# A change to a kernel

A Trainium2 kernel in raw Bass. Each change is traced through the code before it is run; then its result is given, and at the end why.

## The inputs

From the reference program:

~~~python
kernel_name = 'mk_decoder_preln_d1_seqx_r8_ea71b9'
~~~

The reference program's inputs, by name, type and shape:

~~~text
x: float32 [16, 128, 256]
fside_S2_0: float32 [128]
ctx_2048: float32 [16, 128, 256]
L0_attn_Wq: float32 [256, 256]
L0_attn_bq: float32 [256]
L0_attn_Wk: float32 [256, 256]
L0_attn_bk: float32 [256]
L0_attn_Wv: float32 [256, 256]
L0_attn_bv: float32 [256]
L0_attn_Wo: float32 [256, 256]
L0_attn_bo: float32 [256]
L0_xattn_k: float32 [16, 256]
L0_ffn_gate_w: float32 [16, 256]
L0_ffn_expert_gate_up: float32 [16, 352, 256]
L0_ffn_expert_down: float32 [16, 256, 176]
L0_ffn_shared_gate_up: float32 [1408, 256]
L0_ffn_shared_down: float32 [256, 704]
L0_ffn_shared_gate_vec: float32 [1, 256]
~~~

## The kernel

This version passes the check below. Parts that the changes do not touch are left out, as marked.

~~~python
from contextlib import ExitStack
import numpy as np
import concourse.bass as bass
from concourse import mybir
ALU = mybir.AluOpType
ACT = mybir.ActivationFunctionType
F32 = mybir.dt.float32
F16 = mybir.dt.float16
BF16 = mybir.dt.bfloat16
X = mybir.AxisListType.X
P = 128
E = 256
KC = E // P
HEADS, HD = 16, 16
GROUPS, SIDE = 16, 8
EXPERTS, TOP, INTER, SHARED = 16, 4, 176, 704
CHUNK = 512
# ... lines 18 to 21 left out
UNITS = KC + DT * E // UNIT
RING = 4
WS = 64.0
# ... lines 25 to 31 stand in the diff
def tiles(c):
    return [min(P, width(c) - t) for t in range(0, width(c), P)]
def segments(c):
    bounds = [(0, SHARED, EXPERTS)] + [(SHARED + e * INTER, SHARED + (e + 1) * INTER, e) for e in range(EXPERTS)]
    at, end = c * CHUNK, c * CHUNK + width(c)
# ... lines 37 to 39 left out
        self.b, self.half, self.par = b, half, par
def numbered(b):
    return Row(b, b // 2, b % 2)
class Signal:
    def __init__(self, sem, per):
        self.sem, self.per = sem, per
    def value(self, row, k=None, back=0):
        k = self.per if k is None else k
        return row.b * self.per + (k - back * self.per)
    def wait(self, eng, row, k=None, back=0):
        if isinstance(row.b, int) and row.b < back:
# ... lines 51 to 57 stand in the diff
        def sb(name, shape, dt=F32):
            return stack.enter_context(nc.sbuf_tensor(name, shape, dt))
        def sem(name):
            return stack.enter_context(nc.semaphore(name))
        def signal(name, per=1):
            return Signal(sem(name), per)
        wa = [sb(f"w_attn_{n}", [P, KC, AW], F16) for n in ("hi", "lo")]
# ... lines 65 to 84 stand in the diff
        var = [sb(f"ln_var{n}", [P, 1]) for n in range(3)]
        rstd = [sb(f"ln_rstd{n}", [P, 1]) for n in range(3)]
# ... lines 87 to 96 stand in the diff
        pT = [sb(f"probs_t_{n}", [P, 4, 4, P], F16) for n in ("hi", "lo")]
        mx = sb("row_neg_max", [P, 4, 4])
# ... lines 99 to 105 stand in the diff
        z = scratch[:, 2048:3072]
        sk1, sk2, o2, o2f = (scratch[:, n:n + E].rearrange("p (c n) -> p c n", c=KC)
                             for n in range(3072, 4096, E))
        kvh = [sb(f"kv_{n}", [P, KC, GROUPS, SIDE * SIDE], F16) for n in ("hi", "lo")]
        sks = sb("skip_sum", [P, KC, GROUPS])
        skc = sb("skip_out", [P, KC, P])
        places = stage[:].rearrange("p r n -> p (r n)")
        late = iter(np.cumsum([0, E, E, CHUNK, CHUNK, CHUNK, CHUNK]).tolist())
        def take(n, dt=F32):
            at = next(late)
# ... lines 116 to 135 left out
        def bank(name):
            return stack.enter_context(nc.psum_tensor(name, [P, 512], F32))
        pg, pu, ph, pacc = bank("ps_gate"), bank("ps_up"), bank("ps_inner_t"), bank("ps_out")
        pf = stack.enter_context(nc.psum_tensor("ps_front", [P, 4, 512], F32))
# ... lines 140 to 144 left out
        s_c = [sem(f"ctx_loaded{i}") for i in range(2)]
# ... lines 146 to 149 left out
        s_once = sem("constants_set")
# ... lines 151 to 155 left out
        xb_ready = signal("x_plus_bias_ready")
# ... lines 157 to 173 stand in the diff
        probs_T = signal("probs_transposed", 4)
# ... lines 175 to 178 left out
        o_ready = signal("attn_out_ready")
# ... lines 180 to 187 stand in the diff
        sk_mul = signal("skip_multiplied", 2)
# ... lines 189 to 191 left out
        gated = signal("conv_gated", 4)
        gsum = signal("conv_summed", 4)
        o2_ready = signal("conv_out_ready")
# ... lines 195 to 219 left out
        ring = lambda g: pf[:, g, :]
        def products(first, last):
            terms = ((0, 0), (0, 1), (1, 0))
            return [(a, b, first and n == 0, last and n == 2) for n, (a, b) in enumerate(terms)]
        ATT, MIX, MOE = 0, 1, 2
        def step(eng, att, mix, moe, prev, pieces, gate, turn, up, down, finish, fill=None):
            rows = (att, mix, moe)
# ... lines 227 to 248 left out
        def steps(eng, *fns, prepare=None):
# ... lines 250 to 265 left out
            turn, down, finish = fns[2], fns[4], fns[5]
# ... lines 267 to 273 stand in the diff
                return wgu[half][:, c, n].rearrange("p s n -> p (s n)")
            return wd[half][:, c].rearrange("p t n -> p (t n)")
        def wait_apart(eng, *waits):
            values = [v if isinstance(v, int) else eng.to_reg(v) for _, v in waits]
            eng.wait_ge(s_const, NCONST)
            for (semaphore, _), value in zip(waits, values):
                eng.wait_ge(semaphore, value)
# ... lines 281 to 283 left out
        def _(sp):
            def load_x(row):
                if not (isinstance(row.b, int) and row.b < 2):
                    wait_apart(sp, (normed[0].sem, normed[0].value(row, back=2)),
                               (xb_ready.sem, xb_ready.value(row, back=2)))
# ... lines 289 to 303 stand in the diff
            sp.dma_start(stage_a[:, AW:KC * AW], w_attn[:, AW:KC * AW]).then_inc(s_wa[1], 16)
# ... lines 305 to 307 left out
            for u in range(NC * UNITS):
                if u == RING:
                    sp.wait_ge(s_wa_lo, KC)
                    sp.dma_start(scratch[:], toep).then_inc(s_toep, 16)
# ... lines 312 to 335 left out
        def _(pe):
            def t_norm(pe, row):
                normed[0].wait(pe, row)
                lhs_lo.wait(pe, row, back=1)
                for c in range(KC):
                    last = nc.tensor.transpose(ring(3)[:, c * P:(c + 1) * P], xn[0][:, c * P:(c + 1) * P], id_sb[:])
                last.then_inc(xn_T.sem, 1)
            def project_qk(pe, row):
# ... lines 344 to 385 stand in the diff
                def piece(pe, row):
                    exped.wait(pe, row, g + 1)
                    if g < 2:
                        exped.wait(pe, row, g + 3)
                    else:
                        pT_lo.wait(pe, row, g - 1)
                    for s in range(4):
                        last = nc.tensor.transpose(ring(2 + g % 2)[:, s * P:(s + 1) * P], sm[:, g, s, :], id_sb[:])
                    last.then_inc(probs_T.sem, 1)
                return piece
            def attend(pe, row):
                pT_hi.wait(pe, row)
                pT_lo.wait(pe, row)
# ... lines 399 to 405 stand in the diff
                last.then_inc(av_ready.sem, 1)
# ... lines 407 to 411 left out
            def out_proj(pe, row):
                lhs_hi.wait(pe, row, 2)
                lhs_lo.wait(pe, row, 2)
                for kc in range(KC):
                    for a, b, first, end in products(kc == 0, kc == KC - 1):
# ... lines 417 to 438 stand in the diff
                            pe.wait_ge(s_t_lo, 1)
                    else:
                        gated.wait(pe, row, 2)
                    for h in range(8 * half, 8 * half + 8):
                        to = ring(h // 4 % 2)[:, (h % 4) * P:(h % 4) * P + P]
# ... lines 444 to 457 left out
            def t_norm3(pe, row):
# ... lines 459 to 462 left out
            def router(pe, row):
# ... lines 464 to 506 left out
            def down(pe, row, c):
# ... lines 508 to 511 left out
                for t, n in enumerate(tiles(c)):
                    for a, b, first, end in products(c == 0 and t == 0, c == NC - 1 and t == len(tiles(c)) - 1):
                        last = nc.tensor.matmul(pacc[:, 0:E], hT[a][0:n, t, :], wd[b][0:n, c, t, :],
                                                start=first, stop=end)
# ... lines 516 to 528 stand in the diff
            def lhs_split(n):
                def piece(act, row):
                    (xn_T, o_T)[n].wait(act, row)
                    if n == 0:
                        wo_ready.wait(act, row, back=1)
                    else:
                        v_ready.wait(act, row)
# ... lines 536 to 552 stand in the diff
                nc.scalar.activation(v_sb[0][:, :, 0:HD], v_f[:], ACT.Copy).then_inc(v_hi.sem, 1)
            def exp_probs(g):
                def piece(act, row):
                    maxed.wait(act, row, g + 1)
                    probs_T.wait(act, row, g + 1, back=1)
                    for s in range(4):
                        last = nc.scalar.activation(sm[:, g, s, :], ring(2 + g % 2)[:, s * P:(s + 1) * P],
                                                    ACT.Exp, bias=mx[:, g, s:s + 1])
                    last.then_inc(exped.sem, 1)
                return piece
            def copy_probs(g):
                def piece(act, row):
                    probs_T.wait(act, row, g + 1)
                    av_ready.wait(act, row, back=1)
                    nc.scalar.activation(pT[0][:, g, :, :].rearrange("p s n -> p (s n)"), ring(2 + g % 2),
                                         ACT.Copy).then_inc(pT_hi.sem, 1)
                return piece
            def split_kv(half):
                def piece(act, row):
                    kv_ready.wait(act, row, half + 1)
                    conv_ready.wait(act, row, half + 1, back=1)
                    groups = slice(8 * half, 8 * half + 8)
# ... lines 575 to 587 stand in the diff
                    up_ready.wait(act, row, back=2)
                nc.scalar.activation(xT[row.par][0][:].rearrange("p c n -> p (c n)"), ring(1)[:, 0:E],
                                     ACT.Copy).then_inc(xT_hi.sem, 1)
# ... lines 591 to 619 left out
            for kc in range(KC):
                act.wait_ge(s_wa[kc], 16)
                nc.scalar.activation(wa[0][:, kc, :], stage_a[:, kc * AW:(kc + 1) * AW], ACT.Copy,
                                     scale=WS).then_inc(s_wa_hi, 1)
            def split_toeplitz(act):
                act.wait_ge(s_toep, 16)
                nc.scalar.activation(toep_w[0][:].rearrange("p g c n -> p (g c n)"), scratch[:], ACT.Copy,
                                     scale=WS).then_inc(s_t_hi, 1)
            def prepare(act, u):
                if u == TOEP_AT:
                    split_toeplitz(act)
                c, n = divmod(u, UNITS)
                act.wait_ge(s_stage[u % RING], 16 * (u // RING + 1))
# ... lines 633 to 643 stand in the diff
        def _(dve):
            def norm(n, src_of, ready, used):
                def stats(dve, row):
                    ready(dve, row)
                    nc.vector.bn_stats(st6[n][:], src_of(row)).then_inc(ln_step[n].sem, 1)
                    wait_apart(dve, (ln_step[n].sem, ln_step[n].value(row, 1)))
                    nc.vector.bn_aggr(mv[n][:], st6[n][:]).then_inc(ln_step[n].sem, 1)
                    ln_step[n].wait(dve, row, 2)
                    nc.vector.tensor_scalar(var[n][:], mv[n][:, 1:2], EPS, None, ALU.add)\
                        .then_inc(ln_step[n].sem, 1)
                def result(dve, row):
                    rstd_ready[n].wait(dve, row)
                    used.wait(dve, row, back=1)
                    nc.vector.tensor_scalar(xn[n][:], src_of(row), mv[n][:, 0:1], rstd[n][:],
                                            ALU.subtract, ALU.mult).then_inc(normed[n].sem, 1)
# ... lines 659 to 665 stand in the diff
                    lhs_hi.wait(dve, row, n + 1)
                    nc.vector.tensor_tensor(tT[1][:].rearrange("p c n -> p (c n)"), ring(3)[:, 0:E],
                                            tT[0][:].rearrange("p c n -> p (c n)"), ALU.subtract)\
                        .then_inc(lhs_lo.sem, 1)
                return piece
# ... lines 671 to 677 stand in the diff
                v_hi.wait(dve, row)
                nc.vector.tensor_tensor(v_sb[1][:, :, 0:HD], v_f[:], v_sb[0][:, :, 0:HD], ALU.subtract)\
                    .then_inc(v_lo.sem, 1)
            def split_probs(g):
                def piece(dve, row):
                    pT_hi.wait(dve, row, g + 1)
                    nc.vector.tensor_tensor(pT[1][:, g, :, :].rearrange("p s n -> p (s n)"), ring(2 + g % 2),
# ... lines 685 to 707 stand in the diff
                    nc.vector.tensor_reduce(mx[:, g, :], ring(2 + g % 2).rearrange("p (s n) -> p s n", n=P), X,
                                            ALU.max, negate=True).then_inc(maxed.sem, 1)
                return piece
# ... lines 711 to 726 left out
            def skip_sum(dve, row):
# ... lines 728 to 732 left out
            def gate_conv(half, c):
                def piece(dve, row):
                    k = 2 * half + c
                    conv_ready.wait(dve, row, half + 1)
                    if k > 0:
                        gsum.wait(dve, row, k)
                    else:
                        gsum.wait(dve, row, back=1)
                        o2_ready.wait(dve, row, back=1)
# ... lines 742 to 748 stand in the diff
                    gated.wait(dve, row, k + 1)
                    nc.vector.tensor_reduce(o2[:, c, half * 64:half * 64 + 64],
                                            z[:, k % 2 * 512:k % 2 * 512 + 512].rearrange("p (n i) -> p n i", i=SIDE),
                                            X, ALU.add).then_inc(gsum.sem, 1)
                return piece
            def residual2(dve, row):
                o2_T.wait(dve, row)
                if not (isinstance(row.b, int) and row.b < 2):
                    dve.wait_ge(s_y[row.par], row.half * 16)
                nc.vector.scalar_tensor_tensor(out=x2[row.par][:], in0=ring(0)[:, 0:E], scalar=1.0 / WS, in1=x1[:],
                                               op0=ALU.mult, op1=ALU.add).then_inc(x2_ready.sem, 1)
            def moe_x_lo(dve, row):
# ... lines 761 to 807 left out
            def up(dve, row, c):
# ... lines 809 to 817 left out
                for lo, hi, e in segments(c):
                    last = nc.vector.scalar_tensor_tensor(
# ... lines 820 to 822 left out
            def finish(dve, row):
                down_done.wait(dve, row)
                nc.vector.scalar_tensor_tensor(out=x2[row.par][:], in0=pacc[:, 0:E], scalar=1.0 / WS,
                                               in1=x2[row.par][:], op0=ALU.mult, op1=ALU.add)\
# ... lines 827 to 837 stand in the diff
                dve.wait_ge(s_wa_hi, kc + 1)
                nc.vector.scalar_tensor_tensor(out=wa[1][:, kc, :], in0=stage_a[:, kc * AW:(kc + 1) * AW],
                                               scalar=WS, in1=wa[0][:, kc, :], op0=ALU.mult,
                                               op1=ALU.subtract).then_inc(s_wa_lo, 1)
            def split_toeplitz(dve):
                dve.wait_ge(s_t_hi, 1)
                nc.vector.scalar_tensor_tensor(out=toep_w[1][:].rearrange("p g c n -> p (g c n)"), in0=scratch[:],
                                               scalar=WS, in1=toep_w[0][:].rearrange("p g c n -> p (g c n)"),
                                               op0=ALU.mult, op1=ALU.subtract).then_inc(s_t_lo, 1)
            def prepare(dve, u):
# ... lines 848 to 851 left out
                nc.vector.scalar_tensor_tensor(out=unit_of(1, c, n), in0=stage[:, u % RING], scalar=WS,
                                               in1=unit_of(0, c, n), op0=ALU.mult, op1=ALU.subtract)\
                    .then_inc(s_w_lo, 1)
# ... lines 855 to 869 stand in the diff
        def _(pool):
            def add_bias(pool, row):
# ... lines 872 to 899 stand in the diff
                def piece(pool, row):
                    kv_hi.wait(pool, row, half + 1)
                    groups = slice(8 * half, 8 * half + 8)
                    nc.gpsimd.tensor_tensor(kvh[1][:, :, groups, :], kv[:, :, groups, :], kvh[0][:, :, groups, :],
                                            ALU.subtract).then_inc(kv_lo.sem, 1)
# ... lines 905 to 911 stand in the diff
                                        ALU.mult).then_inc(sk_mul.sem, 1)
            def skip_out(pool, row):
# ... lines 914 to 920 stand in the diff
                gsum.wait(pool, row)
                sk_out.wait(pool, row)
                o2_T.wait(pool, row, back=1)
                nc.gpsimd.tensor_tensor(o2f[:], o2[:], skc[:], ALU.add).then_inc(o2_ready.sem, 1)
            def root(n):
                def piece(pool, row):
                    ln_step[n].wait(pool, row)
                    nc.gpsimd.tensor_tensor(rstd[n][:], var[n][:], minus_half[:], ALU.pow)\
                        .then_inc(rstd_ready[n].sem, 1)
# ... lines 930 to 941 stand in the diff
    exps = -np.arange(0, HD, 2, dtype=np.float32) / np.float32(HD)
# ... lines 943 to 951 stand in the diff
    return {
# ... lines 953 to 966 stand in the diff
    ups = np.concatenate([sgu[SHARED:], egu[:, INTER:].reshape(-1, E)])
    downs = np.concatenate([sd.T, ed.transpose(0, 2, 1).reshape(-1, E)])
# ... lines 969 to 973 left out
    return np.concatenate([gu, dn], axis=1).reshape(NCHUNK * UNITS, P, UNIT)
def toeplitz(k):
# ... lines 976 to 996 stand in the diff
    nc = bacc.Bacc("TRN2", target_bir_lowering=False, num_devices=1)
# ... lines 998 to 1005 left out
~~~

## The check

Each version is built for the chip and then run in the instruction-level simulator with its race detector on. The run must end, and the outputs must be finite and agree with the reference within bounds. A version can fail by a data race, a semaphore race, a deadlock, NaN or inf, wrong values, a read of memory that it has not written, or a refusal by the build. The simulator fills memory that was never written with NaN and refuses most reads of bytes that still belong to an earlier tile. The race detector takes semaphore waits and drains, with what follows from them, as order. Queue order serves between TensorE's matmuls and transposes, except in the row-tile case below; on another engine it does not order a compute instruction's write after an earlier compute instruction's read, whatever the distance. It also counts as data races, when nothing orders them, two engines on one PSUM bank and 32-partition quadrant, reads included; two matmuls from different row tiles of one tiling mode into one bank and quadrant; and two Pool instructions in which different Q7 cores both read or both write the same 16 partitions, the cores being counted from each operand's start partition. A wait on an engine's compute instruction covers its earlier compute instructions. Most reads of SBUF or PSUM bytes last written under another tensor's name are refused, padding included.

## Change 1, to the kernel above

~~~diff
--- before.py
+++ after.py
@@ -25,7 +25,8 @@
 SILU = 0.5 / (WS * WS)
 EPS = 1e-5
 NEG = -1e30
-QK, V0, O0, R0, NR = 8 * P, 8 * P, 8 * P + E, 8 * P + 2 * E, EXPERTS + 1
+V0, O0, R0, NR = 2 * E, 3 * E, 4 * E, EXPERTS + 1
+ROWS = 64
 AW = R0 + 20
 def width(c):
     return min(CHUNK, INNER - c * CHUNK)
@@ -51,7 +52,7 @@
             return
         eng.wait_ge(self.sem, self.value(row, k, back))
 def build(nc, x, ctx_in, w_attn, w_moe, toep, bias_qk, bias_v, bias_o, skip,
-          trig, causal, ident, halves, out):
+          trig, causal, ident, out):
     NB = x.shape[0]
     stack = ExitStack()
     with stack:
@@ -65,20 +66,20 @@
         wgu = [sb(f"w_gate_up_{n}", [P, NCHUNK, KC, 2, CHUNK], F16) for n in ("hi", "lo")]
         wd = [sb(f"w_down_{n}", [P, NCHUNK, DT, E], F16) for n in ("hi", "lo")]
         toep_w = [sb(f"toeplitz_{n}", [P, GROUPS, 2, P], F16) for n in ("hi", "lo")]
-        bqk_sb = sb("bias_qk_sb", [P, 8])
+        bqk_sb = sb("bias_qk_sb", [P, 2 * E])
         bv_sb = sb("bias_v_sb", [P, E])
         bo_sb = sb("bias_o_sb", [P, E])
         skip_sb = sb("skip_sb", [P, P])
         skip64 = sb("skip_scaled_once", [P, P])
-        trig_sb = sb("trig_sb", [P, 2, 2, P])
+        trig_sb = sb("trig_sb", [P, 2, 2, HD])
         causal_sb = sb("causal_sb", [P, P])
         causal_b = sb("causal_bf16", [P, P], BF16)
         id_b = sb("identity_bf16", [P, P], BF16)
         id_sb = sb("identity", [P, P])
-        halves_sb = sb("halves_sb", [P, 2])
+        id_h = sb("identity_fp16", [P, P], F16)
         stage = sb("stage_moe", [P, RING, UNIT])
         x_sb = [sb(f"x_sb{i}", [P, E]) for i in range(2)]
-        c_sb = [sb(f"ctx_sb{i}", [P, E]) for i in range(2)]
+        c_sb = [sb(f"ctx_t_sb{i}", [P, KC, P]) for i in range(2)]
         xb = sb("x_plus_bias", [P, E])
         st6 = [sb(f"ln_stats{n}", [P, 6]) for n in range(3)]
         mv = [sb(f"ln_mean_var{n}", [P, 2]) for n in range(3)]
@@ -87,10 +88,11 @@
         xn = [sb(f"x_norm{n}", [P, E]) for n in range(3)]
         minus_half = sb("minus_half", [P, 1])
         tT = [sb(f"lhs_t_{n}", [P, KC, P], F16) for n in ("hi", "lo")]
-        qkb = sb("qk_biased", [P, 8, P])
-        qk = sb("qk_cos_then_roped", [P, 2, 2, P])
-        rs = sb("rope_sin", [P, 2, 2, P])
-        kmask = sb("k_by_parity", [P, 2, KC, P])
+        qkb = sb("qk_biased", [P, 2, HEADS, HD])
+        qk = sb("qk_cos_then_roped", [P, 2, HEADS, HD])
+        rs = sb("rope_sin", [P, 2, HEADS, HD])
+        terms = [sb(f"{n}_terms", [P, HEADS, ROWS], F16) for n in "qk"]
+        termT = [sb(f"{n}_terms_t", [P, HEADS // 2, P], F16) for n in "qk"]
         v_f = sb("v_biased", [P, HEADS, HD])
         v_sb = [sb(f"v_{n}", [P, HEADS, HD + 1], F16) for n in ("hi", "lo")]
         sm = sb("probs", [P, 4, 4, P])
@@ -99,7 +101,7 @@
         rsum = sb("softmax_recip", [P, HEADS])
         o_sb = sb("attn_out", [P, E])
         x1 = sb("x1", [P, E])
-        vcT = sb("v_ctx_t", [P, 2, KC, P])
+        vT = sb("v_t", [P, KC, P])
         scratch = sb("scratch", [P, 2 * GROUPS * P])
         stage_a = scratch[:, 0:KC * AW]
         kv = scratch[:, 0:2048].rearrange("p (c h n) -> p c h n", c=KC, h=GROUPS)
@@ -157,17 +159,20 @@
         xn_T = signal("xn_transposed")
         lhs_hi = signal("lhs_hi", 2)
         lhs_lo = signal("lhs_lo", 2)
-        q_ready = signal("q_projected")
-        k_ready = signal("k_projected")
+        qk_ready = signal("qk_projected")
         v_ready = signal("v_projected")
-        qk_biased = signal("qk_biased", 2)
+        qk_biased = signal("qk_biased")
         v_done = signal("v_done")
         v_hi = signal("v_hi")
         v_lo = signal("v_lo")
-        cos_done = signal("cos_done", 2)
-        sin_done = signal("sin_done", 2)
-        roped = signal("roped", 2)
-        k_masked = signal("k_masked")
+        cos_done = signal("cos_done")
+        sin_done = signal("sin_done")
+        roped = signal("roped")
+        term_hi = signal("qk_term_hi", 2)
+        term_lo = signal("qk_term_lo", 2)
+        terms_T = signal("qk_transposed", 2)
+        qT_ready = signal("q_t_ready")
+        kT_ready = signal("k_t_ready")
         scored = signal("scored", 2)
         maxed = signal("maxed", 4)
         exped = signal("exped", 4)
@@ -180,8 +185,8 @@
         o_T = signal("attn_out_transposed")
         wo_ready = signal("wo_ready")
         x1_ready = signal("x1_ready")
-        vc_T = signal("v_ctx_transposed")
-        vc_ready = signal("v_ctx_ready")
+        v_T = signal("v_transposed")
+        vT_ready = signal("v_t_ready")
         kv_ready = signal("kv_ready", 2)
         kv_hi = signal("kv_hi", 2)
         kv_lo = signal("kv_lo", 2)
@@ -267,7 +272,7 @@
             turn(eng, numbered(NB - 1), NC - 1)
             down(eng, numbered(NB - 1), NC - 1)
             finish(eng, numbered(NB - 1))
-        NCONST = 16 * 8
+        NCONST = 16 * 7
         TOEP_AT = 5
         def unit_of(half, c, n):
             if n < KC:
@@ -289,15 +294,14 @@
                 sp.dma_start(x_sb[row.par][:], x[row.b]).then_inc(s_x[row.par], 16)
             def load_ctx(row):
                 if not (isinstance(row.b, int) and row.b < 2):
-                    wait_apart(sp, (vc_T.sem, vc_T.value(row, back=2)))
+                    wait_apart(sp, (o2_ready.sem, o2_ready.value(row, back=2)))
                 sp.dma_start(c_sb[row.par][:], ctx_in[row.b]).then_inc(s_c[row.par], 16)
             def store_row(row):
                 wait_apart(sp, (y_ready.sem, y_ready.value(row)))
                 sp.dma_start(out[row.b], x2[row.par][:]).then_inc(s_y[row.par], 16)
-            for dst, src in ((id_sb, ident), (bqk_sb, bias_qk), (trig_sb, trig), (causal_sb, causal),
-                             (halves_sb, halves)):
+            for dst, src in ((id_sb, ident), (trig_sb, trig), (causal_sb, causal)):
                 sp.dma_start(dst[:], src).then_inc(s_const, 16)
-            for dst, src in ((bv_sb, bias_v), (bo_sb, bias_o), (skip_sb, skip)):
+            for dst, src in ((bqk_sb, bias_qk), (bv_sb, bias_v), (bo_sb, bias_o), (skip_sb, skip)):
                 sp.dma_start(dst[:], src.partition_broadcast(P)).then_inc(s_const, 16)
             sp.dma_start(stage_a[:, 0:AW], w_attn[:, 0:AW]).then_inc(s_wa[0], 16)
             load_x(numbered(0))
@@ -344,42 +348,48 @@
                 lhs_hi.wait(pe, row, 1)
                 lhs_lo.wait(pe, row, 1)
                 x1_ready.wait(pe, row, back=1)
-                for side, ready in ((0, q_ready), (1, k_ready)):
-                    for t in range(4):
-                        col = (4 * side + t) * P
-                        for kc in range(KC):
-                            for a, b, first, end in products(kc == 0, kc == KC - 1):
-                                last = nc.tensor.matmul(ring(2 + side)[:, t * P:(t + 1) * P],
-                                                        wa[a][:, kc, col:col + P], tT[b][:, kc, :],
-                                                        start=first, stop=end)
-                    last.then_inc(ready.sem, 1)
-            def project_v(pe, row):
-                qk_biased.wait(pe, row, 1)
                 for kc in range(KC):
                     for a, b, first, end in products(kc == 0, kc == KC - 1):
-                        last = nc.tensor.matmul(ring(2)[:, 0:E], tT[a][:, kc, :], wa[b][:, kc, V0:V0 + E],
+                        last = nc.tensor.matmul(ring(2), tT[a][:, kc, :], wa[b][:, kc, 0:2 * E],
+                                                start=first, stop=end)
+                last.then_inc(qk_ready.sem, 1)
+            def project_v(pe, row):
+                lhs_hi.wait(pe, row, 1)
+                lhs_lo.wait(pe, row, 1)
+                for kc in range(KC):
+                    for a, b, first, end in products(kc == 0, kc == KC - 1):
+                        last = nc.tensor.matmul(ring(3)[:, 0:E], tT[a][:, kc, :], wa[b][:, kc, V0:V0 + E],
                                                 start=first, stop=end)
                 last.then_inc(v_ready.sem, 1)
+            def t_terms(side):
+                def piece(pe, row):
+                    term_hi.wait(pe, row, side + 1)
+                    term_lo.wait(pe, row, side + 1)
+                    qk_biased.wait(pe, row)
+                    v_done.wait(pe, row)
+                    to = ring(2 + side).bitcast(F16)
+                    for j in range(HEADS // 2):
+                        two = terms[side][:, 2 * j:2 * j + 2, :].rearrange("p h r -> p (h r)")
+                        last = nc.tensor.transpose(to[:, j * P:(j + 1) * P], two, id_h[:])
+                    last.then_inc(terms_T.sem, 1)
+                return piece
             def scores(half):
                 def piece(pe, row):
                     if half == 0:
-                        roped.wait(pe, row)
-                        k_masked.wait(pe, row)
-                        qk_biased.wait(pe, row)
-                        v_done.wait(pe, row)
+                        qT_ready.wait(pe, row)
+                        kT_ready.wait(pe, row)
                     else:
                         exped.wait(pe, row, 2)
                     for bank in (2, 3):
-                        nc.tensor.matmul(ring(bank).rearrange("p (s n) -> p s n", n=P), id_b[:], causal_b[:].rearrange("p (a n) -> p a n", a=1).broadcast_to([P, 4, P]),
+                        nc.tensor.matmul(ring(bank).rearrange("p (s n) -> p s n", n=P), id_b[:],
+                                         causal_b[:].rearrange("p (a n) -> p a n", a=1).broadcast_to([P, 4, P]),
                                          start=True, stop=False, skip_group_check=True)
-                    for c in range(KC):
-                        for e in range(2):
-                            for g in range(2 * half, 2 * half + 2):
-                                rows = slice(32 * g, 32 * g + 32)
-                                s = 2 * c + e
-                                last = nc.tensor.matmul(ring(2 + g % 2)[:, s * P:(s + 1) * P], qk[rows, 0, c, :],
-                                                        kmask[rows, e, c, :], start=False, stop=True,
-                                                        skip_group_check=True)
+                    for n in range(8):
+                        h = 8 * half + n
+                        rows = slice(h % 2 * ROWS, h % 2 * ROWS + 3 * HD)
+                        last = nc.tensor.matmul(ring(2 + n % 2)[:, n // 2 * P:(n // 2 + 1) * P],
+                                                termT[0][rows, h // 2, :], termT[1][rows, h // 2, :],
+                                                start=False, stop=True, skip_group_check=True)
                     last.then_inc(scored.sem, 1)
                 return piece
             def t_probs(g):
@@ -399,7 +409,7 @@
                 v_hi.wait(pe, row)
                 v_lo.wait(pe, row)
                 for h in range(HEADS):
-                    g, s = (h % 8) // 2, 2 * (h // 8) + h % 2
+                    g, s = 2 * (h // 8) + h % 2, h % 8 // 2
                     for a, b, first, end in products(True, True):
                         last = nc.tensor.matmul(ring(2)[:, h * 17:h * 17 + 17], pT[a][:, g, s, :],
                                                 v_sb[b][:, h, :], start=first, stop=end)
@@ -417,22 +427,19 @@
                         last = nc.tensor.matmul(ring(2)[:, 0:E], tT[a][:, kc, :], wa[b][:, kc, O0:O0 + E],
                                                 start=first, stop=end)
                 last.then_inc(wo_ready.sem, 1)
-            def t_vc(pe, row):
+            def t_v(pe, row):
                 normed[1].wait(pe, row)
-                pe.wait_ge(s_c[row.par], row.half * 16 + 16)
                 lg_ready.wait(pe, row, back=1)
                 gth_ready.wait(pe, row, back=1)
-                for n, src in ((0, xn[1]), (1, c_sb[row.par])):
-                    for c in range(KC):
-                        at = (2 * n + c) * P
-                        last = nc.tensor.transpose(ring(0)[:, at:at + P], src[:, c * P:(c + 1) * P], id_sb[:])
-                last.then_inc(vc_T.sem, 1)
+                for c in range(KC):
+                    last = nc.tensor.transpose(ring(0)[:, c * P:(c + 1) * P], xn[1][:, c * P:(c + 1) * P], id_sb[:])
+                last.then_inc(v_T.sem, 1)
             def conv(half):
                 def piece(pe, row):
                     kv_hi.wait(pe, row, half + 1)
                     kv_lo.wait(pe, row, half + 1)
                     if half == 0:
-                        vc_ready.wait(pe, row)
+                        vT_ready.wait(pe, row)
                         xT_lo.wait(pe, row, back=1)
                         if isinstance(row.b, int) and row.b == 0:
                             pe.wait_ge(s_t_hi, 1)
@@ -516,13 +523,13 @@
                 last.then_inc(down_done.sem, 1)
             pe.wait_ge(s_const, NCONST)
             pe.wait_ge(s_wa_lo, KC)
-            pe.wait_ge(s_once, 7)
+            pe.wait_ge(s_once, 10)
             pieces = {0.3: [(MIX, attend)], 0.6: [(MIX, t_attn)], 1.3: [(MIX, out_proj), (ATT, t_norm)],
-                      2.3: [(MIX, t_vc), (ATT, project_qk)], 2.6: [(ATT, project_v)],
-                      3.3: [(ATT, scores(0))], 3.6: [(MIX, conv(0))],
+                      2.3: [(MIX, t_v), (ATT, project_qk), (ATT, project_v)],
+                      3.3: [(ATT, t_terms(0)), (ATT, t_terms(1))], 3.6: [(ATT, scores(0)), (MIX, conv(0))],
                       4.3: [(ATT, scores(1))], 4.6: [(MIX, conv(1))],
                       5.3: [(ATT, t_probs(0)), (ATT, t_probs(1))], 5.6: [(MIX, t_conv)],
-                      6.3: [(ATT, t_probs(2)), (MIX, t_norm3), (ATT, t_probs(3))], 6.6: [(MIX, router)]}
+                      6.3: [(MIX, t_norm3), (ATT, t_probs(2)), (ATT, t_probs(3))], 6.6: [(MIX, router)]}
             steps(pe, pieces, gate, turn, up, down, none)
         @block.scalar
         def _(act):
@@ -536,17 +543,21 @@
                     nc.scalar.activation(tT[0][:].rearrange("p c n -> p (c n)"), ring(3)[:, 0:E],
                                          ACT.Copy).then_inc(lhs_hi.sem, 1)
                 return piece
-            def biased(side):
+            def split_terms(side):
                 def piece(act, row):
-                    (q_ready, k_ready)[side].wait(act, row)
-                    cos_done.wait(act, row, back=1)
-                    sin_done.wait(act, row, back=1)
-                    for t in range(4):
-                        n = 4 * side + t
-                        last = nc.scalar.activation(qkb[:, n, :], ring(2 + side)[:, t * P:(t + 1) * P],
-                                                    ACT.Identity, bias=bqk_sb[:, n:n + 1], scale=1.0 / WS)
-                    last.then_inc(qk_biased.sem, 1)
-                return piece
+                    roped.wait(act, row)
+                    terms_T.wait(act, row, side + 1, back=1)
+                    places = terms[side][:, :, 0:2 * HD if side == 0 else 3 * HD]
+                    places = places.rearrange("p h (t d) -> p h t d", d=HD)
+                    places = places if side == 0 else places[:, :, 0:3:2, :]
+                    nc.scalar.activation(places, qk[:, side].rearrange("p h (a d) -> p h a d", a=1)
+                                         .broadcast_to([P, HEADS, 2, HD]), ACT.Copy).then_inc(term_hi.sem, 1)
+                return piece
+            def copy_qT(act, row):
+                terms_T.wait(act, row, 1)
+                scored.wait(act, row, back=1)
+                nc.scalar.activation(termT[0][:].rearrange("p j n -> p (j n)"), ring(2).bitcast(F16), ACT.Copy)\
+                    .then_inc(qT_ready.sem, 1)
             def split_v(act, row):
                 v_done.wait(act, row)
                 av_ready.wait(act, row, back=1)
@@ -575,13 +586,12 @@
                     nc.scalar.activation(kvh[0][:, :, groups, :], kv[:, :, groups, :], ACT.Copy)\
                         .then_inc(kv_hi.sem, 1)
                 return piece
-            def copy_vc(act, row):
-                vc_T.wait(act, row)
-                gated.wait(act, row, back=1)
-                o2_ready.wait(act, row, back=1)
+            def copy_vT(act, row):
+                v_T.wait(act, row)
                 kv_ready.wait(act, row, back=1)
-                nc.scalar.activation(vcT[:].rearrange("p a c n -> p (a c n)"), ring(0),
-                                     ACT.Copy).then_inc(vc_ready.sem, 1)
+                sk_mul.wait(act, row, 1, back=1)
+                nc.scalar.activation(vT[:].rearrange("p c n -> p (c n)"), ring(0)[:, 0:E],
+                                     ACT.Copy).then_inc(vT_ready.sem, 1)
             def moe_x_hi(act, row):
                 xn3_T.wait(act, row)
                 if not (isinstance(row.b, int) and row.b < 2):
@@ -633,11 +643,12 @@
                 nc.scalar.activation(unit_of(0, c, n), stage[:, u % RING], ACT.Copy, scale=WS)\
                     .then_inc(s_w_hi, 1)
             pieces = {0: [(MOE, router_exp)], 0.6: [(MIX, lhs_split(1))], 1.3: [(ATT, lhs_split(0))],
-                      2.3: [(MIX, copy_vc), (ATT, biased(0)), (ATT, biased(1)), (MIX, split_kv(0))],
-                      3.3: [(ATT, split_v), (MIX, split_kv(1)), (ATT, exp_probs(0)), (ATT, exp_probs(1))],
+                      2.3: [(MIX, copy_vT)], 3: [(ATT, split_terms(0)), (ATT, split_terms(1)), (MIX, split_kv(0))],
+                      3.3: [(ATT, copy_qT), (ATT, split_v), (MIX, split_kv(1))],
+                      4: [(ATT, exp_probs(0)), (ATT, exp_probs(1))],
                       4.3: [(ATT, exp_probs(2)), (ATT, exp_probs(3))],
                       5.3: [(ATT, copy_probs(0)), (ATT, copy_probs(1))],
-                      6.3: [(ATT, copy_probs(2)), (MIX, moe_x_hi), (ATT, copy_probs(3))],
+                      6.3: [(MIX, moe_x_hi), (ATT, copy_probs(2)), (ATT, copy_probs(3))],
                       6.6: [(MIX, gate_tanh)]}
             steps(act, pieces, gate, turn, none, none, none, prepare=prepare)
         @block.vector
@@ -659,7 +670,7 @@
                 return stats, result
             norm1 = norm(0, lambda row: x_sb[row.par][:],
                          lambda dve, row: dve.wait_ge(s_x[row.par], row.half * 16 + 16), xn_T)
-            norm2 = norm(1, lambda row: x1[:], lambda dve, row: x1_ready.wait(dve, row), vc_T)
+            norm2 = norm(1, lambda row: x1[:], lambda dve, row: x1_ready.wait(dve, row), v_T)
             norm3 = norm(2, lambda row: x2[row.par][:], lambda dve, row: x2_ready.wait(dve, row), xn3_T)
             def lhs_split(n):
                 def piece(dve, row):
@@ -671,7 +682,7 @@
             def v_bias(dve, row):
                 v_ready.wait(dve, row)
                 nc.vector.scalar_tensor_tensor(
-                    out=v_f[:], in0=ring(2)[:, 0:E].rearrange("p (h d) -> p h d", d=HD), scalar=1.0 / WS,
+                    out=v_f[:], in0=ring(3)[:, 0:E].rearrange("p (h d) -> p h d", d=HD), scalar=1.0 / WS,
                     in1=bv_sb[:].rearrange("p (h d) -> p h d", d=HD), op0=ALU.mult, op1=ALU.add)\
                     .then_inc(v_done.sem, 1)
             def split_v(dve, row):
@@ -685,23 +696,33 @@
                                             pT[0][:, g, :, :].rearrange("p s n -> p (s n)"), ALU.subtract)\
                         .then_inc(pT_lo.sem, 1)
                 return piece
-            def rope(side):
+            def bias_qk(dve, row):
+                qk_ready.wait(dve, row)
+                sin_done.wait(dve, row, back=1)
+                nc.vector.scalar_tensor_tensor(out=qkb[:].rearrange("p s h d -> p (s h d)"), in0=ring(2),
+                                               scalar=1.0 / WS, in1=bqk_sb[:], op0=ALU.mult, op1=ALU.add)\
+                    .then_inc(qk_biased.sem, 1)
+            def rope_cos(dve, row):
+                qk_biased.wait(dve, row)
+                term_hi.wait(dve, row, back=1)
+                nc.vector.tensor_tensor(qk[:], qkb[:], trig_sb[:, :, 0:1, :].broadcast_to([P, 2, HEADS, HD]),
+                                        ALU.mult).then_inc(cos_done.sem, 1)
+            def rope_sum(dve, row):
+                cos_done.wait(dve, row)
+                sin_done.wait(dve, row)
+                nc.vector.tensor_tensor(qk[:], qk[:], rs[:], ALU.add).then_inc(roped.sem, 1)
+            def split_terms(side):
                 def piece(dve, row):
-                    qk_biased.wait(dve, row, side + 1)
-                    scored.wait(dve, row, back=1)
-                    cos = trig_sb[:, side, 0:1, :].broadcast_to([P, 2, P])
-                    nc.vector.tensor_tensor(qk[:, side], qkb[:, 4 * side:4 * side + 2, :], cos, ALU.mult)\
-                        .then_inc(cos_done.sem, 1)
-                    cos_done.wait(dve, row, side + 1)
-                    sin_done.wait(dve, row, side + 1)
-                    nc.vector.tensor_tensor(qk[:, side], qk[:, side], rs[:, side], ALU.add).then_inc(roped.sem, 1)
-                return piece
-            def mask_keys(dve, row):
-                roped.wait(dve, row)
+                    term_hi.wait(dve, row, side + 1)
+                    at = 2 * HD if side == 0 else HD
+                    nc.vector.tensor_tensor(terms[side][:, :, at:at + HD], qk[:, side], terms[side][:, :, 0:HD],
+                                            ALU.subtract).then_inc(term_lo.sem, 1)
+                return piece
+            def copy_kT(dve, row):
+                terms_T.wait(dve, row, 2)
                 scored.wait(dve, row, back=1)
-                for e in range(2):
-                    last = nc.vector.tensor_scalar(kmask[:, e], qk[:, 1], halves_sb[:, e:e + 1], None, ALU.mult)
-                last.then_inc(k_masked.sem, 1)
+                nc.vector.tensor_copy(termT[1][:].rearrange("p j n -> p (j n)"), ring(3).bitcast(F16))\
+                    .then_inc(kT_ready.sem, 1)
             def row_max(g):
                 def piece(dve, row):
                     scored.wait(dve, row, g // 2 + 1)
@@ -742,7 +763,7 @@
                     G2 = GROUPS // 2
                     y = pf[:, 0:2, :].rearrange("p b (h c n) -> p (b h) c n", h=4, c=2)[:, :, c, :]
                     y = y.rearrange("p h (j i) -> p h j i", i=SIDE)
-                    cT = vcT[:, 1, c, half * 64:half * 64 + 64].rearrange("p (h a i) -> p h a i", a=1, i=SIDE)
+                    cT = c_sb[row.par][:, c, half * 64:half * 64 + 64].rearrange("p (h a i) -> p h a i", a=1, i=SIDE)
                     zz = z[:, k % 2 * 512:k % 2 * 512 + 512].rearrange("p (h j i) -> p h j i", j=SIDE, i=SIDE)
                     nc.vector.tensor_tensor(zz, y, cT.broadcast_to([P, G2, SIDE, SIDE]), ALU.mult)\
                         .then_inc(gated.sem, 1)
@@ -827,11 +848,14 @@
                     .then_inc(y_ready.sem, 1)
             nc.vector.memset(v_sb[0][:, :, HD:HD + 1], 1.0).then_inc(s_once, 1)
             nc.vector.memset(v_sb[1][:, :, HD:HD + 1], 0.0).then_inc(s_once, 1)
+            for side in range(2):
+                nc.vector.memset(terms[side][:, :, 3 * HD:ROWS], 0.0).then_inc(s_once, 1)
             nc.vector.memset(lg[:, EXPERTS:], NEG).then_inc(s_once, 1)
             nc.vector.memset(picks[:, TOP:], NEG).then_inc(s_once, 1)
-            dve.wait_ge(s_once, 4)
+            dve.wait_ge(s_once, 6)
             dve.wait_ge(s_const, NCONST)
             nc.vector.tensor_copy(id_b[:], id_sb[:]).then_inc(s_once, 1)
+            nc.vector.tensor_copy(id_h[:], id_sb[:]).then_inc(s_once, 1)
             nc.vector.tensor_copy(causal_b[:], causal_sb[:]).then_inc(s_once, 1)
             nc.vector.tensor_scalar(skip64[:], skip_sb[:], WS, None, ALU.mult).then_inc(s_once, 1)
             for kc in range(KC):
@@ -855,15 +879,14 @@
             pieces = {0: [(ATT, norm1[0])],
                       0.3: [(ATT, norm1[1]), (MIX, normalise), (MOE, choose)], 0.6: [(MIX, lhs_split(1))],
                       1.3: [(ATT, lhs_split(0)), (MIX, residual1), (MIX, norm2[0])], 2: [(MIX, norm2[1])],
-                      2.3: [(ATT, rope(0)), (ATT, rope(1)), (ATT, mask_keys)],
-                      3: [(ATT, v_bias)],
-                      3.3: [(ATT, split_v), (ATT, row_max(0)), (ATT, row_max(1))],
-                      3.6: [(MIX, skip_sum), (MIX, gate_conv(0, 0))], 4: [(MIX, gate_conv(0, 1))],
-                      4.3: [(ATT, row_max(2)), (ATT, row_max(3))],
-                      4.6: [(MIX, gate_conv(1, 0))], 5: [(MIX, gate_conv(1, 1))],
+                      2.3: [(ATT, bias_qk), (ATT, rope_cos), (ATT, v_bias), (ATT, rope_sum)],
+                      3: [(ATT, split_terms(0)), (ATT, split_terms(1))],
+                      3.3: [(ATT, split_v), (ATT, copy_kT)], 3.6: [(ATT, row_max(0)), (ATT, row_max(1))],
+                      4: [(MIX, gate_conv(0, 0))], 4.3: [(MIX, gate_conv(0, 1)), (ATT, row_max(2)), (ATT, row_max(3))],
+                      4.6: [(MIX, skip_sum), (MIX, gate_conv(1, 0))], 5: [(MIX, gate_conv(1, 1))],
                       5.3: [(ATT, split_probs(0)), (ATT, split_probs(1))],
                       5.6: [(MIX, residual2), (MIX, norm3[0])], 6: [(MIX, norm3[1])],
-                      6.3: [(ATT, split_probs(2)), (MIX, moe_x_lo), (ATT, split_probs(3))],
+                      6.3: [(MIX, moe_x_lo), (ATT, split_probs(2)), (ATT, split_probs(3))],
                       6.6: [(MIX, logits), (MIX, top)]}
             steps(dve, pieces, gate, turn, up, none, finish, prepare=prepare)
         @block.gpsimd
@@ -872,28 +895,30 @@
                 pool.wait_ge(s_x[row.par], row.half * 16 + 16)
                 x1_ready.wait(pool, row, back=1)
                 nc.gpsimd.tensor_tensor(xb[:], x_sb[row.par][:], bo_sb[:], ALU.add).then_inc(xb_ready.sem, 1)
-            def rope_sin(side):
-                def piece(pool, row):
-                    qk_biased.wait(pool, row, side + 1)
-                    roped.wait(pool, row, side + 1, back=1)
-                    sin = trig_sb[:, side, 1:2, :].broadcast_to([P, 2, P])
-                    nc.gpsimd.tensor_tensor(rs[:, side], qkb[:, 4 * side + 2:4 * side + 4, :], sin, ALU.mult)\
-                        .then_inc(sin_done.sem, 1)
-                return piece
+            def rope_sin(pool, row):
+                qk_biased.wait(pool, row)
+                roped.wait(pool, row, back=1)
+                pairs = lambda t: t.rearrange("p s h (n two) -> p s h n two", two=2)
+                for odd in range(2):
+                    last = nc.gpsimd.tensor_tensor(
+                        pairs(rs[:])[:, :, :, :, odd], pairs(qkb[:])[:, :, :, :, 1 - odd],
+                        pairs(trig_sb[:, :, 1:2, :])[:, :, :, :, odd].broadcast_to([P, 2, HEADS, HD // 2]), ALU.mult)
+                last.then_inc(sin_done.sem, 1)
             def products_kv(half):
                 def piece(pool, row):
-                    vc_ready.wait(pool, row)
+                    vT_ready.wait(pool, row)
+                    pool.wait_ge(s_c[row.par], row.half * 16 + 16)
                     if isinstance(row.b, int) and row.b == 0:
                         pool.wait_ge(s_t_hi, 1)
                         pool.wait_ge(s_t_lo, 1)
                     G2 = GROUPS // 2
                     cols = slice(half * 64, half * 64 + 64)
                     for c in range(KC):
-                        vT = vcT[:, 0, c, cols].rearrange("p (h a i) -> p h a i", a=1, i=SIDE)
-                        cT = vcT[:, 1, c, cols].rearrange("p (h j a) -> p h j a", a=1, j=SIDE)
+                        vs = vT[:, c, cols].rearrange("p (h a i) -> p h a i", a=1, i=SIDE)
+                        cs = c_sb[row.par][:, c, cols].rearrange("p (h j a) -> p h j a", a=1, j=SIDE)
                         last = nc.gpsimd.tensor_tensor(
                             kv[:, c, half * G2:(half + 1) * G2, :].rearrange("p h (j i) -> p h j i", i=SIDE),
-                            cT.broadcast_to([P, G2, SIDE, SIDE]), vT.broadcast_to([P, G2, SIDE, SIDE]), ALU.mult)
+                            cs.broadcast_to([P, G2, SIDE, SIDE]), vs.broadcast_to([P, G2, SIDE, SIDE]), ALU.mult)
                     last.then_inc(kv_ready.sem, 1)
                 return piece
             def split_kv(half):
@@ -905,7 +930,7 @@
                 return piece
             def skip_products(pool, row):
                 sk_sum.wait(pool, row, back=1)
-                nc.gpsimd.tensor_tensor(sk1[:], vcT[:, 0], vcT[:, 1], ALU.mult).then_inc(sk_mul.sem, 1)
+                nc.gpsimd.tensor_tensor(sk1[:], vT[:], c_sb[row.par][:], ALU.mult).then_inc(sk_mul.sem, 1)
                 sk_mul.wait(pool, row, 1)
                 nc.gpsimd.tensor_tensor(sk2[:], sk1[:],
                                         skip64[:].rearrange("p (a n) -> p a n", a=1).broadcast_to([P, KC, P]),
@@ -914,7 +939,7 @@
                 sk_sum.wait(pool, row)
                 o2_ready.wait(pool, row, back=1)
                 nc.gpsimd.tensor_tensor(skc[:].rearrange("p c (g j) -> p (c g) j", j=SIDE),
-                                        vcT[:, 1].rearrange("p c (g j) -> p (c g) j", j=SIDE),
+                                        c_sb[row.par][:].rearrange("p c (g j) -> p (c g) j", j=SIDE),
                                         sks[:].rearrange("p c (g a) -> p (c g) a", a=1)
                                         .broadcast_to([P, KC * GROUPS, SIDE]), ALU.mult).then_inc(sk_out.sem, 1)
             def conv_out(pool, row):
@@ -930,12 +955,12 @@
                 return piece
             nc.gpsimd.memset(minus_half[:], -0.5).then_inc(s_half, 1)
             pool.wait_ge(s_half, 1)
-            pool.wait_ge(s_once, 7)
+            pool.wait_ge(s_once, 10)
             pool.wait_ge(s_const, NCONST)
             pieces = {0: [(ATT, root(0))], 1.3: [(MIX, root(1))],
-                      2.3: [(MIX, products_kv(0)), (ATT, rope_sin(0)), (ATT, rope_sin(1)), (MIX, products_kv(1)),
+                      2.3: [(MIX, products_kv(0)), (ATT, rope_sin), (MIX, products_kv(1)),
                             (MIX, split_kv(0)), (MIX, split_kv(1)), (MIX, skip_products)],
-                      4: [(MIX, skip_out)], 5: [(MIX, conv_out)], 5.6: [(MIX, root(2)), (ATT, add_bias)]}
+                      4.6: [(MIX, skip_out)], 5: [(MIX, conv_out)], 5.6: [(MIX, root(2)), (ATT, add_bias)]}
             steps(pool, pieces, none, none, none, none, none)
 def rope_tables():
     pos = np.arange(P, dtype=np.float32)[:, None]
@@ -943,9 +968,7 @@
     thetas = np.repeat(np.power(np.float32(10000.0), exps), 2)
     angles = (pos * thetas[None, :]).astype(np.float32)
     sign = np.where(np.arange(HD) % 2 == 0, -1.0, 1.0)
-    cos = np.cos(angles).T
-    sin = np.sin(angles).T * sign[:, None]
-    both = np.stack([np.tile(cos, (P // HD, 1)), np.tile(sin, (P // HD, 1))], axis=1).astype(np.float32)
+    both = np.stack([np.cos(angles), np.sin(angles) * sign], axis=1).astype(np.float32)
     return np.stack([both * np.float32(HD ** -0.5), both], axis=1)
 def constants():
     at = np.arange(P)
@@ -953,14 +976,12 @@
         "trig": rope_tables(),
         "causal": np.where(at[None, :] > at[:, None], NEG, 0.0).astype(np.float32),
         "ident": np.eye(P, dtype=np.float32),
-        "halves": np.stack([(at // HD) % 2 == 0, (at // HD) % 2 == 1], axis=1).astype(np.float32),
     }
 def by_rows(w):
     return w.reshape(KC, P, -1).transpose(1, 0, 2)
 def attention_weights(Wq, Wk, Wv, Wo, gate_w, gate_vec):
-    swap = np.arange(E) ^ 1
     pad = np.zeros((E, AW - R0 - NR), np.float32)
-    w = np.concatenate([Wq, Wq[:, swap], Wk, Wk[:, swap], Wv, Wo, gate_w.T, gate_vec.T, pad], axis=1)
+    w = np.concatenate([Wq, Wk, Wv, Wo, gate_w.T, gate_vec.T, pad], axis=1)
     return by_rows(w).reshape(P, KC * AW)
 def expert_weights(egu, ed, sgu, sd):
     gates = np.concatenate([sgu[:SHARED], egu[:, :INTER].reshape(-1, E)])
@@ -976,21 +997,19 @@
     padded = np.concatenate([np.zeros((GROUPS, P - 1), np.float32), k], axis=1)
     at = P - 1 + np.arange(2 * P)[None, :] - np.arange(P)[:, None]
     return padded[:, at].transpose(1, 0, 2).reshape(P, GROUPS, 2, P)
-def bias_columns(bq, bk):
-    swap = np.arange(E) ^ 1
-    return np.stack([b.reshape(KC, P)[c] for b in (bq, bq[swap], bk, bk[swap]) for c in range(KC)], axis=1)
 def kernel(**inputs):
     import concourse.bacc as bacc
     from concourse.bass_utils import run_bass_kernel_spmd
     a = {n: np.asarray(v) for n, v in inputs.items()}
     arrays = {
-        "x": a["x"], "ctx_in": a["ctx_2048"],
+        "x": a["x"],
+        "ctx_in": a["ctx_2048"].reshape(-1, P, KC, P).transpose(0, 3, 2, 1),
         "w_attn": attention_weights(a["L0_attn_Wq"], a["L0_attn_Wk"], a["L0_attn_Wv"], a["L0_attn_Wo"],
                                     a["L0_ffn_gate_w"], a["L0_ffn_shared_gate_vec"]),
         "w_moe": expert_weights(a["L0_ffn_expert_gate_up"], a["L0_ffn_expert_down"],
                                 a["L0_ffn_shared_gate_up"], a["L0_ffn_shared_down"]),
         "toep": toeplitz(a["L0_xattn_k"]),
-        "bias_qk": bias_columns(a["L0_attn_bq"], a["L0_attn_bk"]),
+        "bias_qk": np.concatenate([a["L0_attn_bq"], a["L0_attn_bk"]]),
         "bias_v": a["L0_attn_bv"], "bias_o": a["L0_attn_bo"], "skip": a["fside_S2_0"],
         **constants(),
     }
~~~

### Trace

1. Hunks in order.
   - Constants: V0=512, O0=768, R0=1024, AW=1044, ROWS=64.
   - `halves` leaves; bqk_sb becomes [P,512], trig_sb [P,2,2,16]; id_h is new.
   - c_sb becomes [P,KC,P], already transposed; qkb, qk and rs become token-major; `terms` and `termT` replace kmask; vT replaces vcT.
   - Signals: qk_ready, term_hi, term_lo, terms_T, qT_ready, kT_ready, v_T, vT_ready.
   - NCONST is 7*16. load_ctx waits on o2_ready.
   - PE: project_qk in bank 2, project_v in bank 3, fp16 transposes into banks 2/3, scores with 48-row contraction, new attend index, t_v.
   - ACT: split_terms, copy_qT, copy_vT. DVE: bias_qk, rope_cos, rope_sum, split_terms, copy_kT. Pool: rope_sin, and c_sb as direct operand.
   - s_once 10; piece tables; host layouts.

2. Counts. Constant DMAs: three plus four give 7*16=112, equal to NCONST. s_once: v_sb 2, terms 2, lg, picks make 6, the DVE wait; id_b, id_h, causal_b, skip64 make 10, the PE and Pool waits. Host columns: 512+256+256+16+1+3=1044=AW. stage_a needs 2088 of scratch's 4096 columns. These agree.

3. Space, per partition: `terms` and `termT` add 8192 B, bqk 2016, id_h 256. Removed: wa 4096, qkb 2048, kmask 2048, trig 1792, vcT 1024, halves 8. The total shrinks by 552 B.

4. Banks 2 and 3 at projection. `nc.tensor.matmul(ring(2), ...)` writes 512 fp32, one whole bank. The earlier reader of bank 2 is residual1 (out_proj's result); `x1_ready.wait(pe, row, back=1)` covers it. project_v writes bank 3, where t_norm's transposes were read by ACT (lhs_hi 1) and DVE (lhs_lo 1); both are waited for. DVE bias_qk reads bank 2 while PE writes bank 3: different banks.
   Does tT survive until both projections end? ACT `lhs_split(1)` waits v_ready, and project_v follows project_qk on PE, whose matmuls complete in program order. It survives.

5. qkb and qk. bias_qk waits qk_ready and `sin_done back=1`; the prior rope_cos read of qkb was closed by rope_sum's `cos_done.wait`. rope_cos overwrites qk; ACT's readers are covered by `term_hi back=1` (both sides, value 2b). DVE's own split_terms of the previous row also read qk, and queue order does not serve there. Which line orders it? `qk_biased.wait(dve, row)` awaits bias_qk of this row, issued on DVE after those reads, and such a wait covers earlier instructions. rope_sum waits cos_done and sin_done, so the in-place add is ordered.

6. rope_sin on Pool: two instructions, odd=0 and odd=1, with shapes [P,2,16,8], three free dims as in the kv products. rs even takes qkb odd times signed sin, which matches the host's sign (-1 for even). All operands start at partition 0 and cover the same cores. The rs reuse is held by `roped back=1`. The increment stands on the second instruction and covers the first. trig's host shape is [P,2,2,16] with q scaled by 16**-0.5, float32 by the astype.

7. Terms. Per head of 64 columns, q holds hi in 0:16 and 16:32, lo in 32:48; k holds hi in 0:16 and, through `0:3:2`, 32:48, with lo in 16:32. The sum over 48 rows is hi·hi + hi·lo + lo·hi. Columns 48:64 are set to zero by memset, so the transpose reads nothing unwritten. Reuse: ACT waits `terms_T(side+1, back=1)`; DVE's lo follows through term_hi. The last transpose of the previous row had waited term_lo, so DVE's read of hi is also over.

8. Transposes into `ring(2 + side).bitcast(F16)`: [P,1024] fp16, eight blocks of 128, exactly 2 KiB. The Trainium skill's PSUM page says a transpose writes the input dtype and that 2-byte elements go two per word; unit step, even length and aligned starts keep every element in place. Waits qk_biased and v_done free both banks. Then ACT reads bank 2 and DVE bank 3, at 2-byte reads, which are allowed. termT reuse: both copies wait `scored back=1`, i.e. both halves.

9. Scores. h=8*half+n: n=0 uses rows 0:48 and bank 2; n=1 rows 64:112 and bank 3; n=7 rows 64:112, bank 3, slot 3. Do two row tiles meet in one bank? Parity fixes both tile and bank, so no. The mask matmul is a 128-row instruction with start=True, clearing the bank's bits and setting its 512 columns; the later ones add. The mixture of a 128-row mask with smaller row tiles is not two row tiles of one mode. qT_ready and kT_ready cover the earlier reads of both banks; half 1 waits exped 2.
   Attend: h=0 gives g=0,s=0; h=5 gives g=1,s=2; h=15 gives g=3,s=3. Scores put h=5 in bank 3, slot 2, which row_max(1) and exp_probs(1) read. Consistent.

10. v and context. t_v writes bank 0, copy_vT reads it, conv(0) waits vT_ready before overwriting. vT's readers are products_kv and sk1: `kv_ready back=1` and `sk_mul ... 1, back=1` value 2b-1, which is the first product of row b-1. Dropped are gated and o2_ready; skip_out and gate_conv now read c_sb instead, so they no longer concern vT.
    kv rewrite: Pool's split_kv of the previous row read kv on the same engine. The sk_mul wait inside copy_vT, passed on by vT_ready, covers it since skip_products follows split_kv; ACT's read was closed by Pool's kv_hi wait.

11. c_sb lifetime. The load of row b waits o2_ready(b-2). conv_out waits gsum (all four gated reads) and sk_out, and follows the other Pool reads. First read: Pool waits s_c itself; DVE's gate_conv is ordered through conv_ready, kv_hi, kv_ready. The host array [b,p,c,token] matches c_sb's indices. SP's position of load_ctx in a step is left out; o2_ready(b-2) comes from the step whose mix row is b-2, before row b's own mix step, so no demand on that load itself is visible.

12. Deadlock by keys. PE 2.3 → DVE 2.3 (with Pool 2.3) → ACT 3 → DVE 3 → PE 3.3 → ACT/DVE 3.3 → PE 3.6 → DVE 3.6 → ACT 4 → PE 4.3 → DVE 4.3. conv(1) at 4.6 needs gated 2, from DVE 4.3. skip_sum at 4.6 feeds Pool 4.6. conv_out at 5 needs gsum from DVE 5. At 6.3, t_norm3 leads on PE and the moe_x pieces lead on ACT and DVE, then probabilities 2, 3; t_probs(3) needs pT_lo 2 or later pieces only in that order. Among the waits traced here, no producer stands behind its consumer. The step body itself is left out.

13. Names: `terms` inside `products` is local; `bias_qk` as a DVE function is local to that block, so SP's DMA still takes the parameter; products_kv renamed its locals, so vT there is the buffer.

14. Weighing: no fault found. The riskiest access is the fp16 transpose into banks 2/3 followed by mixed row tiles, closed by `qT_ready.wait`/`kT_ready.wait` and the parity in `ring(2 + n % 2)`. The remaining doubt is the unseen SP order and the builder's acceptance of the views. The forecast is a pass.

Verdict before the run: it passes the check (chance of passing: 82 in 100).

### Result

The version passed the check.

## Why change 1 passed

A near version failed with a data race:

~~~text
PsumBankConflict: PSUM bank conflict (core 0): PE WRITE(ps_front) and the earlier PE WRITE(ps_front) both use PSUM bank 6, partitions 0-31, and nothing orders them: the earlier instruction is PE instruction #33 and engine PE is only synchronized with PE instructions through #30. PSUM collision: two Tensor Engine matmuls from different row tiles (stationary operands at SBUF partitions 0 and 64, tiling mode 64x128) write the same PSUM bank quadrant (partitions 0-127 and 0-127) without ordering. The PE array runs different row tiles of one tiling mode concurrently; on trn2 this is NRT error 1004 (PSUM_COLLISION) at 4 or more fp32 columns per matmul and silently wrong sums at 1-2 columns.
[cut]
~~~

From that version to this one:

~~~diff
--- before.py
+++ after.py
@@ -388,5 +388,5 @@
                         h = 8 * half + n
                         rows = slice(h % 2 * ROWS, h % 2 * ROWS + 3 * HD)
-                        last = nc.tensor.matmul(ring(2 + n // 4)[:, n % 4 * P:(n % 4 + 1) * P],
+                        last = nc.tensor.matmul(ring(2 + n % 2)[:, n // 2 * P:(n // 2 + 1) * P],
                                                 termT[0][rows, h // 2, :], termT[1][rows, h // 2, :],
                                                 start=False, stop=True, skip_group_check=True)
@@ -410,5 +410,5 @@
                 v_lo.wait(pe, row)
                 for h in range(HEADS):
-                    g, s = divmod(h, 4)
+                    g, s = 2 * (h // 8) + h % 2, h % 8 // 2
                     for a, b, first, end in products(True, True):
                         last = nc.tensor.matmul(ring(2)[:, h * 17:h * 17 + 17], pT[a][:, g, s, :],
~~~

The riskiest place is `scores`. Its 48-row matmuls read `rows = slice(h % 2 * ROWS, h % 2 * ROWS + 3 * HD)`, so even heads start at SBUF partition 0 and odd heads at 64. These are two row tiles of one mode, and nothing orders their consecutive matmuls.

The rule comes from the check and the message, and the PSUM page states it too: different row tiles must not write one PSUM bank at the same time, and software must keep them apart.

The line that does so is `ring(2 + n % 2)[:, n // 2 * P:(n // 2 + 1) * P]`. Since h is 8 * half + n, n and h have the same parity. Even heads write only `ring(2)` and odd heads only `ring(3)`, in slots 0 to 3.

The near version wrote `ring(2 + n // 4)`, which put n = 0 to 3, of both parities, into `ring(2)`. Its message names `ps_front`, stationary operands at partitions 0 and 64, and mode 64x128. The pair is likely heads 0 and 1, the first two after the mask matmuls.

`attend` reads by the same layout: `g, s = 2 * (h // 8) + h % 2, h % 8 // 2`.

The trace in hindsight. The forecast was right. Step 9 decided it: "Parity fixes both tile and bank, so no" is the reason the near version's message confirms. The recounts hold: 10464 B added against 11016 B removed gives 552 B less, s_once reaches 6 and then 10, and head 5 sits in bank 3, slot 2. Step 11 rested on the left-out place of `load_ctx`, and step 12 on the left-out body of `step`. The pass settles both for the simulated run, as it does step 14's doubt about the builder's acceptance of the views. A run on a chip is not shown.

To carry over. When a change makes matmuls contract over fewer rows from different start partitions, list the row tile, tiling mode and PSUM bank of each one, and check that no bank and quadrant receives two row tiles of one tiling mode without a wait or an explicit drain between them.
